# A change to a kernel

A Trainium2 kernel in raw Bass. Each change is traced through the code before it is run; then its result is given, and at the end why.

## The inputs

From the reference program:

~~~python
kernel_name = 'mk_prb_d2_jaxref_r4_91a37f'
~~~

The reference program's inputs, by name, type and shape:

~~~text
L0_attn_x: float32 [1, 4096, 256]
L0_attn_Wq: float32 [1024, 256]
L0_attn_Wk: float32 [1024, 256]
L0_attn_Wv: float32 [1024, 256]
L0_attn_Wo: float32 [256, 1024]
L0_attn_Wg: float32 [16, 256]
L0_attn_Wb: float32 [16, 256]
L0_attn_cq_w: float32 [1024, 1, 4]
L0_attn_cq_b: float32 [1024]
L0_attn_ck_w: float32 [1024, 1, 4]
L0_attn_ck_b: float32 [1024]
L0_attn_cv_w: float32 [1024, 1, 4]
L0_attn_cv_b: float32 [1024]
L0_ffn_router_w: float32 [16, 256]
L0_ffn_router_bias: float32 [16]
L0_ffn_up_proj: float32 [16, 256, 128]
L0_ffn_gate_proj: float32 [16, 256, 128]
L0_ffn_down_proj: float32 [16, 128, 256]
L0_ffn_sh_gate: float32 [256, 256]
L0_ffn_sh_up: float32 [256, 256]
L0_ffn_sh_down: float32 [256, 256]
L1_attn_Wq: float32 [256, 256]
L1_attn_bq: float32 [256]
L1_attn_Wk: float32 [256, 256]
L1_attn_bk: float32 [256]
L1_attn_Wv: float32 [256, 256]
L1_attn_bv: float32 [256]
L1_attn_Wo: float32 [256, 256]
L1_attn_bo: float32 [256]
L1_ffn_router_prob: float32 [4, 512, 4]
L1_ffn_norm_w: float32 [256]
L1_ffn_norm_b: float32 [256]
L1_ffn_q_w: float32 [256, 256]
L1_ffn_q_b: float32 [256]
L1_ffn_k_w: float32 [256, 256]
L1_ffn_k_b: float32 [256]
L1_ffn_v_w: float32 [256, 256]
L1_ffn_v_b: float32 [256]
L1_ffn_o_w: float32 [256, 256]
L1_ffn_o_b: float32 [256]
~~~

## The kernel

This version passes the check below. Parts that the changes do not touch are left out, as marked.

~~~python
from contextlib import ExitStack
import numpy as np
import concourse.bass as bass
from concourse import mybir
F32 = mybir.dt.float32
F16 = mybir.dt.float16
U32 = mybir.dt.uint32
ALU = mybir.AluOpType
ACT = mybir.ActivationFunctionType
AX = mybir.AxisListType
P = 128
T = 4096
# ... lines 13 to 18 left out
NPAIR = H0 * KD // P
C = 64
NCH = T // C
CPB = BLK // C
LEVELS = 6
# ... lines 24 to 37 left out
def shape_constants():
    p = np.arange(P)
    half, s = p // C, p % C
    t = np.arange(C)
    eye = np.eye(P)
    same_head = (half[:, None] == half[None, :]).astype(float)
    running = same_head * (s[:, None] <= s[None, :])
    tri = (s[:, None] <= t[None, :]).astype(float)
    future = np.where(tri > 0, 0.0, -1e30)
    doublings = []
    for n in range(LEVELS):
# ... lines 49 to 58 stand in the diff
    keep = np.zeros((P, KC, EX))
    for e in range(EX):
        for c in range(KC):
            keep[:, c, e] = (c * P + p) < (D >> e)
    parts["keep"] = keep.reshape(P, KC * EX)
    parts.update({
        "ones": np.ones((P, P)),
        "before": (p[:, None] < p[None, :]).astype(float),
        "tile_ends": np.tile(np.arange(NT) * P, (P, 1)).astype(float),
        "experts_up_to": (p[:, None] <= np.arange(NE)[None, :]) * (p[:, None] < NE) * 1.0,
        "slots_before": np.tile((p[:, None] < np.arange(NE)[None, :]) * (p[:, None] < NE) * float(P), (1, NT)),
        "tiles_before": np.repeat((p[:, None] < np.arange(NT)[None, :]) * (p[:, None] < NT) * 1.0, NE, 1),
        "slot_tile": np.tile(np.arange(SLOT_TILES), (P, 1)).astype(float),
# ... lines 72 to 76 left out
    return np.ascontiguousarray(np.concatenate(list(parts.values()), 1).astype(np.float32))
# ... lines 78 to 85 left out
def wait_apart(eng, g, *waits):
    values = [eng.to_reg(value) for _, value in waits]
    eng.wait_ge(g.const_in, 16)
    for (sem, _), value in zip(waits, values):
        eng.wait_ge(sem, value)
def phase_norm_router(nc, g, ctx):
    def sb(name, shape, dt=F32):
        return ctx.enter_context(nc.sbuf_tensor(name, shape, dt))
    def ps(name, shape):
        return ctx.enter_context(nc.psum_tensor(name, shape, F32))
    sems = []
    def sem(name):
        sems.append(ctx.enter_context(nc.semaphore(name)))
        return sems[-1]
# ... lines 100 to 133 left out
    z_gates = sb("z_gates", [P, NCH, 2 * NPAIR])
    log_decay = sb("log_decay", [P, NCH, NPAIR])
    CPT = P // NPAIR
    sums_t = sb("sums_t", [P, NCH // CPT, P])
    z_abs = sb("z_abs", [P, NCH, NPAIR])
    z_exp = sb("z_exp", [P, NCH, NPAIR])
    z_ln = sb("z_ln", [P, NCH, NPAIR])
    b_exp = sb("b_exp", [P, NCH, NPAIR])
# ... lines 142 to 153 left out
        sem(s) for s in ("tile_sum_d", "tile_sum_s", "sum_before_d", "n_tok_d", "n_tok_s", "above_d", "n_tile_d", "n_tile_b_d"))
    last_tile_d, last_tile_s, done_by_d, owner_d, owner_s, slot_mm, picked_d, slot_d, slot_s = (
        sem(s) for s in ("last_tile_d", "last_tile_s", "done_by_d", "owner_d", "owner_s", "slot_mm", "picked_d", "slot_d", "slot_s"))
# ... lines 157 to 161 left out
    def _(sp):
        sp.dma_start(g.const[:], g.const_d[:, 0:EARLY_COLS]).then_inc(g.const_in, 16)
# ... lines 164 to 176 left out
        for q in range(NCH // CPT):
            for h in range(2):
                sp.dma_start(g.sums_d[q * CPT:(q + 1) * CPT, h, :].rearrange("c (n t) -> c n t", t=C),
                             sums_t[:, q, h * C:(h + 1) * C]).then_inc(sums_out, 16)
        sp.wait_ge(rows_out, 16 * NB)
        sp.wait_ge(sums_out, 16 * 2 * (NCH // CPT))
    @block.vector
    def _(dve):
# ... lines 185 to 187 left out
        dve.wait_ge(g.const_in, 16)
# ... lines 189 to 194 left out
        def normalise(i):
# ... lines 196 to 198 left out
            for r in range(G):
                v.tensor_scalar(xn[:, r, :], x_all[:, bass.ds(i * G + r, 1), :].rearrange("p a d -> p (a d)"),
                                mean_var[:, r, 0:1], rstd[:, r:r + 1], ALU.subtract, ALU.mult).then_inc(xn_d, 1)
        def add_bias(i):
            dve.wait_ge(lin_d, i + 1)
            v.tensor_tensor(logits[:], p_logits[:, 0:G * NE].rearrange("p (r e) -> p r e", r=G),
                            spread(router_b[:].unsqueeze(1), [P, G, NE]), ALU.add).then_inc(logit_d, 1)
        def route(i):
# ... lines 207 to 210 left out
            v.tensor_tensor(gap[:], top[:, :, 1], top[:, :, 0], ALU.subtract).then_inc(gap_d, 1)
# ... lines 212 to 216 left out
            v.tensor_scalar(total[:], gap_e[:], 1.0, None, ALU.add).then_inc(wt_d, 1)
# ... lines 218 to 220 left out
            v.tensor_scalar(g.weight[:, bass.ds(i * G, G), 0], share[:], 0.5, None, ALU.mult).then_inc(wt_d, 1)
            dve.wait_ge(wt_d, i * 5 + 4)
            v.tensor_tensor(g.weight[:, bass.ds(i * G, G), 1], g.weight[:, bass.ds(i * G, G), 0], gap_e[:], ALU.mult).then_inc(wt_d, 1)
# ... lines 224 to 237 left out
        v.tensor_tensor(both[:], chosen[0][:], chosen[1][:], ALU.add).then_inc(both_d, 1)
        zg, zb = z_gates[:, :, 0:NPAIR], z_gates[:, :, NPAIR:]
        dve.wait_ge(z_d, NB)
        v.scalar_tensor_tensor(z_abs[:], zg, -1.0, zg, ALU.mult, ALU.max).then_inc(tail_v, 1)
        dve.wait_ge(tail_a, 2)
        v.scalar_tensor_tensor(log_decay[:], zg, 0.0, z_ln[:], ALU.min, ALU.subtract).then_inc(tail_v, 1)
        dve.wait_ge(tail_a, 3)
        v.tensor_scalar(b_exp[:], b_exp[:], 1.0, None, ALU.add).then_inc(tail_v, 1)
        dve.wait_ge(tail_v, 3)
        v.reciprocal(g.beta[:], b_exp[:]).then_inc(tail_v, 1)
        def slots():
# ... lines 249 to 252 left out
            v.tensor_tensor(sum_before[:], late_c("tiles_before")[0:NT, :].rearrange("p (r e) -> p r e", e=NE),
                            spread(tile_sum[:].unsqueeze(1), [NT, NT, NE]), ALU.mult).then_inc(sum_before_d, 1)
# ... lines 255 to 259 left out
            v.tensor_reduce(n_tile[:], above[:], AX.X, ALU.add).then_inc(n_tile_d, 1)
            dve.wait_ge(n_tile_d, 1)
            v.tensor_scalar(n_tile_b[:], late_c("ones")[0:NE, :], n_tile[:], None, ALU.mult).then_inc(n_tile_b_d, 1)
# ... lines 263 to 267 left out
            for k in range(TOPK):
                v.tensor_tensor(picked[k][:], chosen[k][:], p_slot[:].rearrange("p (r e) -> p r e", e=NE), ALU.mult).then_inc(picked_d, 1)
            for k in range(TOPK):
                dve.wait_ge(picked_d, k + 1)
                v.tensor_reduce(slot_f[:, k, :], picked[k][:], AX.X, ALU.add).then_inc(slot_d, 1)
# ... lines 273 to 278 left out
        v.tensor_copy(g.cum[:], p_cum[:].rearrange("p (c n) -> p c n", n=NPAIR)).then_inc(tail_v, 1)
# ... lines 280 to 282 left out
    def _(pool):
        po = nc.gpsimd
        po.memset(g.minus_half[:], -0.5).then_inc(eps_d, 1)
        with looped(nc, pool, NB) as i:
            wait_apart(pool, g, (xn_d, i * G), (mean_d, i * G + G))
            po.tensor_scalar(var_eps[:], mean_var[:, :, 1], EPS, None, ALU.add).then_inc(eps_d, 1)
# ... lines 289 to 294 left out
    def _(act):
        a = nc.scalar
        def stage(i):
# ... lines 298 to 300 left out
            for r in range(G):
                act.wait_ge(xt_d, i * G + (r + 1))
                a.activation(xn_t[:, r], p_xt[r][:, 0:D].rearrange("p (c t) -> p c t", c=KC), ACT.Copy).then_inc(stage_d, 1)
            act.dma_start(g.xn_d[bass.ds(i * BLK, BLK), :].rearrange("(r p) d -> p r d", p=P), xn[:]).then_inc(rows_out, 16)
            act.wait_ge(lin_d, i + 1)
            a.activation(z_gates[:, bass.ds(i * CPB, CPB), :], p_gates[:, 0:CPB * 2 * NPAIR].rearrange("p (c n) -> p c n", c=CPB),
                         ACT.Copy).then_inc(z_d, 1)
        def exponential(i):
            act.wait_ge(gap_d, i + 1)
            a.activation(gap_e[:], gap[:], ACT.Exp).then_inc(gap_e_d, 1)
# ... lines 311 to 316 left out
        a.activation(z_exp[:], z_abs[:], ACT.Exp, scale=-1.0).then_inc(tail_a, 1)
        act.wait_ge(tail_a, 1)
        a.activation(z_ln[:], z_exp[:], ACT.Ln, bias=1.0).then_inc(tail_a, 1)
        a.activation(b_exp[:], z_gates[:, :, NPAIR:], ACT.Exp, scale=-1.0).then_inc(tail_a, 1)
    @block.tensor
    def _(pe):
        te = nc.tensor
        pe.wait_ge(w_in, 48)
        pe.wait_ge(g.const_in, 16)
        def products(i):
# ... lines 327 to 334 left out
            for r in range(G):
# ... lines 336 to 338 left out
                for q in range(P // C):
                    at = (r * (P // C) + q) * 2 * NPAIR
                    for h in range(2):
                        for c in range(KC):
                            last = te.matmul(p_gates[h * C:(h + 1) * C, at:at + 2 * NPAIR], xn_t[:, r, c, q * C:(q + 1) * C],
# ... lines 344 to 372 left out
        for q in range(NCH // CPT):
            last = te.transpose(p_xt[0][:, q * P:(q + 1) * P], g.cum[:, q * CPT:(q + 1) * CPT, :].rearrange("p c n -> p (c n)"), g.c("eye"))
        last.then_inc(rows_d, 1)
def phase_projections(nc, g, ctx):
    def sb(name, shape, dt=F32):
        return ctx.enter_context(nc.sbuf_tensor(name, shape, dt))
    def ps(name):
        return ctx.enter_context(nc.psum_tensor(name, [P, 512], F32))
    sems = []
    def sem(name):
        sems.append(ctx.enter_context(nc.semaphore(name)))
        return sems[-1]
# ... lines 385 to 395 left out
    qkv = sb("qkv", [P, 3, CPB, NPAIR, C])
# ... lines 397 to 400 left out
    conv_in, scaled, cleared, zero_d, slots_out = sem("conv_in"), sem("scaled"), sem("cleared"), sem("zero"), sem("slots_out")
# ... lines 402 to 434 left out
        te = nc.tensor
# ... lines 436 to 451 left out
    def _(act):
# ... lines 453 to 455 left out
        act.wait_ge(scaled, 2)
        def one(b):
            for j in range(PROJ):
# ... lines 459 to 463 left out
                a.activation(raw[:, j % RING, HALO:], p_proj[j % RING][:], ACT.Copy).then_inc(raw_d, 1)
                if SQUARE_AT <= j < NPAIR + SQUARE_AT:
# ... lines 466 to 468 left out
                    a.activation(square[:, k % 2, :].rearrange("p (c t) -> p c t", t=C), qkv[:, KEYS, :, k, :], ACT.Square).then_inc(sq_d, 1)
                if j == INVERT_AT:
# ... lines 471 to 473 left out
                    a.activation(norm[:], norm[:], ACT.Exp, scale=-0.5).then_inc(rec_d, 1)
        blocks(act, one)
    @block.vector
    def _(dve):
        v = nc.vector
        dve.wait_ge(conv_in, 32)
        v.tensor_scalar(conv_w[:, QUERIES], conv_w[:, QUERIES], KD ** -0.5, None, ALU.mult).then_inc(scaled, 1)
        v.tensor_scalar(conv_b[:, QUERIES], conv_b[:, QUERIES], KD ** -0.5, None, ALU.mult).then_inc(scaled, 1)
        dve.wait_ge(scaled, 2)
        def one(b):
            for j in range(PROJ):
# ... lines 485 to 489 left out
                for tap in range(HALO):
# ... lines 491 to 494 left out
                    if tap < HALO - 1:
                        v.scalar_tensor_tensor(rows, cols, w, rows, ALU.mult, ALU.add).then_inc(conv_d, 1)
                    else:
                        chunks = "p (c t) -> p c t"
                        v.scalar_tensor_tensor(qkv[:, n, :, p, :], cols.rearrange(chunks, t=C), w, rows.rearrange(chunks, t=C),
                                               ALU.mult, ALU.add).then_inc(done_d, 1)
# ... lines 501 to 507 left out
    def _(pool):
        po = nc.gpsimd
# ... lines 510 to 512 left out
        def one(b):
            for j in range(PROJ):
# ... lines 515 to 518 left out
                for k in range(2 * (j - INVERT_AT), min(2 * (j - INVERT_AT) + 2, NPAIR)) if j >= INVERT_AT else ():
                    pool.wait_ge(rec_d, b + 1)
                    po.tensor_tensor(qkv[:, KEYS, :, k, :], qkv[:, KEYS, :, k, :], norm[:, k, :].rearrange("p (c t) -> p c t", t=C),
                                     ALU.mult).then_inc(key_d, 1)
        blocks(pool, one)
def phase_delta(nc, g, ctx):
    def sb(name, shape, dt=F32):
        return ctx.enter_context(nc.sbuf_tensor(name, shape, dt))
    def ps(name):
        return ctx.enter_context(nc.psum_tensor(name, [P, NPAIR, C], F32))
    sems = []
    def sem(name):
        sems.append(ctx.enter_context(nc.semaphore("d_" + name)))
        return sems[-1]
    def sem2(name):
        return [sem(f"{name}{x}") for x in range(2)]
    W = [P, NPAIR, C]
    NL = LEVELS - 1
# ... lines 537 to 543 stand in the diff
    rel = sb("rel", [P, 4, NPAIR, C + 1])
    upper = [sb(f"upper{x}", W) for x in range(2)]
    k_g = sb("k_g", [P, 4, NPAIR, C])
# ... lines 547 to 552 stand in the diff
    resid = sb("resid", W)
    u = sb("u", W)
    u_dec = sb("u_dec", W)
    state = sb("state", W)
    state_dec = sb("state_dec", W)
    o_t = sb("o_t", [P, 2, NPAIR, C])
    rows = sb("rows", [P, 2, D])
    place = sb("place", [P, 2, TOPK], U32)
    p_pre = [ps(f"pd_pre{x}") for x in range(2)]
    p_low = [ps(f"pd_low{x}") for x in range(2)]
    p_a, p_b = ps("pd_a"), ps("pd_b")
    loaded = [sem(f"loaded{r}") for r in range(4)]
    rows_in = [sem(f"rows_in{r}") for r in range(2)]
# ... lines 566 to 571 stand in the diff
    diff_d, min_d, grow_d, rel_d, relb_d, qg_d, kg_d = (sem2(s) for s in ("diff", "min", "grow", "rel", "relb", "qg", "kg"))
    kk_d, qk_d, upper_d, att_d, off_d, inv1_d, row_d, rows_d = (sem2(s) for s in ("kk", "qk", "upper", "att", "off", "inv1", "row", "rows"))
    half_d, step_d, lowmm_d, lowc_d, upmm_d, up_d = (sem2(s) for s in ("half", "step", "lowmm", "lowc", "upmm", "up"))
    g.used_sems = sems
    def heads():
        for p in range(NPAIR):
            for h in range(2):
                yield p, slice(h * C, (h + 1) * C)
    def per_pair(t, c):
        return spread(t[:, bass.ds(c, 1), :].rearrange("p a n -> p (a n)").unsqueeze(2), W)
    def over_pairs(ap):
        return spread(ap.unsqueeze(1), W)
    class Couple:
        def __init__(self, eng, c, odd, uses):
            keep = (lambda value: value) if isinstance(c, int) else eng.to_reg
            self.c, self.first = c, isinstance(c, int) and c < 2
            self.now, self.last = keep(c + 1), keep(c)
            self.level = [keep(c * NL + n) for n in range(NL + 1)]
            self.chunk = [c * 2 + x for x in range(2)]
# ... lines 591 to 605 left out
            mid = Couple(engine, i * 2 + 2, 0, i + 2)
            late = Couple(engine, i * 2 + 3, 1, i + 2)
            one(Couple(engine, i * 2 + 1, 1, i + 1), mid, late)
            one(mid, late, Couple(engine, i * 2 + 4, 0, i + 3))
        for it in range(2 * TRIPS + 1, LAST + 1):
            one(fixed(engine, it), fixed(engine, it + 1), fixed(engine, it + 2))
    block = ctx.enter_context(nc.Block())
    @block.sync
    def _(sp):
        sp.dma_start(wo[:], g.given["wo_t"].rearrange("(n p) d -> p n d", p=P)).then_inc(wo_in, 16)
# ... lines 616 to 622 stand in the diff
                sp.dma_start(dst[:, r].rearrange("p n t -> p (n t)"), src).then_inc(loaded[r], 16)
        def load_rows(n):
            if not n.first:
                sp.wait_ge(scattered[n.odd], n.emptied)
            sp.dma_start(rows[:, n.odd, :], g.xn_d[bass.ds(n.c * P, P), :]).then_inc(rows_in[n.odd], 16)
        for x in range(2):
            load(fixed(sp, 0), x)
        load_rows(fixed(sp, 0))
        def one(post, pre, ahead):
            if ahead is None:
                return
# ... lines 634 to 639 stand in the diff
        for r in range(2):
            sp.wait_ge(scattered[r], (LAST + 1) // 2 * 32)
    @block.tensor
    def _(pe):
        te = nc.tensor
        def each(out, lhs, rhs):
            for p, hs in heads():
                last = te.matmul(out[hs, p, :], lhs(p, hs), rhs(p, hs), start=True, stop=True)
            return last
        def eye(p, hs):
            return g.c("eye_c")[hs, :]
        def of(buffer, r=None):
            if r is None:
                return lambda p, hs: buffer[hs, p, :]
            return lambda p, hs: buffer[hs, r, p, :]
        def keys_keys(n, x):
            r = n.ring[x]
            wait_apart(pe, g, (loaded[r], n.loads), (up_d[x], n.level[0]))
            each(p_pre[x], of(k_t, r), of(k_t, r)).then_inc(kk_d[x], 1)
        def keys_queries(n, x):
            r = n.ring[x]
            each(p_low[x], of(k_t, r), of(q_t, r)).then_inc(qk_d[x], 1)
# ... lines 662 to 681 stand in the diff
            each(p_pre[x], of(step[x]), of(inv[x])).then_inc(upmm_d[x], 1)
        def residual(n, x):
            r = n.ring[x]
            wait_apart(pe, g, (kg_d[x], n.now), (ocp_d, n.begun[x]), (state_d, n.ended[x]))
            for p, hs in heads():
                te.matmul(p_a[hs, p, :], v_t[hs, r, p, :], g.c("eye_c")[hs, :], start=True, stop=False)
                last = te.matmul(p_a[hs, p, :], k_g[hs, r, p, :], state[hs, p, :], start=False, stop=True)
            last.then_inc(res_d, 1)
        def updates(n, x):
            wait_apart(pe, g, (tok_d, n.last), (up_d[x], n.level[NL]), (ress_d, n.ended[x]))
            each(p_b, of(inv_fin, n.ring[x]), of(resid)).then_inc(w_d, 1)
        def outputs(n, x):
            r = n.ring[x]
            wait_apart(pe, g, (qg_d[x], n.now), (att_d[x], n.now), (u_d, n.ended[x]))
            for p, hs in heads():
                te.matmul(p_a[hs, p, :], state[hs, p, :], q_t[hs, r, p, :], start=True, stop=False)
                last = te.matmul(p_a[hs, p, :], u[hs, p, :], qk[hs, r, p, :], start=False, stop=True)
            last.then_inc(o_d, 1)
        def new_state(n, x):
            wait_apart(pe, g, (rows_d[x], n.now), (udec_d, n.ended[x]))
            each(p_b, of(k_row, n.ring[x]), of(u_dec)).then_inc(new_d, 1)
        def project(n, pairs):
            out = p_b[:].rearrange("p n t -> p (n t)")
            if pairs[0] == 0:
                wait_apart(pe, g, (wo_in, 16), (state_d, n.stated[1]), (ocp_d, n.ended[1]))
            for p in pairs:
                for x in range(2):
                    last = te.matmul(out[x * C:(x + 1) * C, 0:D], o_t[:, x, p, :], wo[:, p, :], start=p == 0, stop=p == NPAIR - 1)
            if pairs[-1] == NPAIR - 1:
                last.then_inc(proj_d, 1)
        def one(post, pre, ahead):
# ... lines 713 to 715 left out
                residual(post, 0)
            if pre is not None:
                keys_keys(pre, 1)
                keys_queries(pre, 0)
                key_rows(pre, 0)
            if post is not None:
                updates(post, 0)
            if pre is not None:
                keys_queries(pre, 1)
                key_rows(pre, 1)
# ... lines 726 to 737 stand in the diff
            for k in range(1, NL):
                if pre is not None:
                    for x in range(2):
                        low(pre, x, k)
                        up(pre, x, k)
                    half(pre, 0, k + 1)
                if post is not None and k <= 3:
                    (updates, outputs, new_state)[k - 1](post, 1)
                if pre is not None:
                    half(pre, 1, k + 1)
            if post is not None:
                project(post, range(0, NPAIR // 2))
            if pre is not None:
                up(pre, 0, NL)
            if post is not None:
# ... lines 753 to 758 stand in the diff
        a = nc.scalar
        act.wait_ge(cleared, 2)
        def grown(n, x):
            r = n.ring[x]
            if not n.first:
                act.wait_ge(sdec_d, n.older[x])
# ... lines 765 to 771 stand in the diff
                act.wait_ge(att_d[x], n.before)
                act.wait_ge(relb_d[x], n.before)
                act.wait_ge(udec_d, n.older[x])
            act.wait_ge(min_d[x], n.now)
            a.activation(rel[:, r, :, 1:], diff[x][:], ACT.Exp).then_inc(rel_d[x], 1)
        def keep_residual(n, x):
            act.wait_ge(res_d, n.ended[x])
            a.activation(resid[:], p_a[:], ACT.Copy).then_inc(ress_d, 1)
        def keep_rows(n, x):
            if not n.first:
                act.wait_ge(new_d, n.older[x])
            act.wait_ge(row_d[x], n.now)
            a.activation(k_row[:, n.ring[x]], p_pre[x][:], ACT.Copy).then_inc(rows_d[x], 1)
        def keep_outputs(n, x):
# ... lines 786 to 794 stand in the diff
            if pre is not None:
                keep_rows(pre, 0)
# ... lines 797 to 813 stand in the diff
                    related(ahead, x)
            if post is not None:
                act.wait_ge(proj_d, post.now)
                a.activation(g.attn_tok[:, bass.ds(post.c, 1), :].rearrange("p a d -> p (a d)"),
                             p_b[:].rearrange("p n t -> p (n t)")[:, 0:D], ACT.Copy).then_inc(tok_d, 1)
        for x in range(2):
            grown(fixed(act, 0), x)
            related(fixed(act, 0), x)
        couples(act, one)
    @block.vector
# ... lines 824 to 835 stand in the diff
                dve.wait_ge(res_d, n.older[x])
            dve.wait_ge(grow_d[x], n.now)
# ... lines 838 to 843 stand in the diff
            r = n.ring[x]
            if not n.first:
                dve.wait_ge(o_d, n.older[x])
            dve.wait_ge(rel_d[x], n.now)
            dve.wait_ge(qk_d[x], n.now)
            v.tensor_tensor(qk[:, r], p_low[x][:], rel[:, r, :, 1:], ALU.mult).then_inc(att_d[x], 1)
        def take_updates(n, x):
            dve.wait_ge(udec_d, n.begun[x])
            dve.wait_ge(w_d, n.ended[x])
            v.tensor_tensor(u[:], p_b[:], per_pair(g.beta, n.chunk[x]), ALU.mult).then_inc(u_d, 1)
        def take_state(n, x):
            dve.wait_ge(sdec_d, n.ended[x])
            dve.wait_ge(new_d, n.ended[x])
            v.tensor_tensor(state[:], state_dec[:], p_b[:], ALU.add).then_inc(state_d, 1)
# ... lines 858 to 863 stand in the diff
            else:
                dve.wait_ge(up_d[x], n.level[k - 1])
            if k == NL and not n.first:
                dve.wait_ge(w_d, n.older[x])
            dve.wait_ge(upmm_d[x], n.level[k])
            v.tensor_tensor(inv[x][:] if k < NL else inv_fin[:, n.ring[x]], inv[x][:], p_pre[x][:], ALU.add).then_inc(up_d[x], 1)
        def one(post, pre, ahead):
            if pre is not None:
                take_upper(pre, 0)
                take_upper(pre, 1)
                attention(pre, 0)
            if post is not None:
                take_updates(post, 0)
            if pre is not None:
                attention(pre, 1)
            if post is not None:
                take_state(post, 0)
            if pre is not None:
                mask_step(pre, 0, 1)
                mask_step(pre, 1, 1)
# ... lines 884 to 889 stand in the diff
                    mask_step(pre, 0, k + 1)
                if post is not None and k in (1, 3):
                    (take_updates if k == 1 else take_state)(post, 1)
                if pre is not None:
                    mask_step(pre, 1, k + 1)
            if ahead is not None:
                decays(ahead, 1)
            if pre is not None:
                for x in range(2):
                    add_up(pre, x, NL)
        for x in range(2):
            decays(fixed(dve, 0), x)
        couples(dve, one)
    @block.gpsimd
    def _(pool):
        po = nc.gpsimd
# ... lines 906 to 911 stand in the diff
        def scale_rel(n, x):
            pool.wait_ge(half_d[x], n.level[0])
            pool.wait_ge(rel_d[x], n.now)
            po.tensor_tensor(upper[x][:], rel[:, n.ring[x], :, 0:C], per_pair(g.beta, n.chunk[x]), ALU.mult).then_inc(relb_d[x], 1)
        def first_inverse(n, x):
            pool.wait_ge(up_d[x], n.level[0])
            pool.wait_ge(upper_d[x], n.now)
# ... lines 919 to 924 stand in the diff
        def grow_queries(n, x):
            r = n.ring[x]
            pool.wait_ge(grow_d[x], n.now)
            pool.wait_ge(qk_d[x], n.now)
            po.tensor_tensor(q_t[:, r], q_t[:, r], grow[:, r, :, 1:], ALU.mult).then_inc(qg_d[x], 1)
        def scatter(n):
            if not n.first:
                pool.wait_ge(scattered[n.odd], n.emptied)
            po.tensor_copy(place[:, n.odd, :], g.slot[:, bass.ds(n.c, 1), :].rearrange("p a k -> p (a k)")).then_inc(place_d, 1)
            wait_apart(pool, g, (place_d, n.now), (rows_in[n.odd], n.filled))
            for k in range(TOPK):
                po.indirect_dma_start(g.slots_d[:, :], bass.IndirectOffsetOnAxis(ap=place[:, n.odd, k:k + 1], axis=0),
                                      rows[:, n.odd, :], None).then_inc(scattered[n.odd], 16)
        def one(post, pre, ahead):
# ... lines 939 to 948 stand in the diff
            if post is not None:
                decay_state(post, 1)
                decay_updates(post, 1)
                scatter(post)
            if ahead is not None:
                for x in range(2):
                    scale_rel(ahead, x)
        for x in range(2):
            scale_rel(fixed(pool, 0), x)
        couples(pool, one)
def phase_experts(nc, g, ctx):
    def sb(name, shape, dt=F32):
        return ctx.enter_context(nc.sbuf_tensor(name, shape, dt))
    sems = []
    def sem(name):
        sems.append(ctx.enter_context(nc.semaphore("e_" + name)))
        return sems[-1]
# ... lines 966 to 986 left out
        sem(n) for n in ("xt", "xtc", "gu", "tanh", "silu", "glu", "ht", "htc", "dn", "y"))
# ... lines 988 to 993 left out
    def _(sp):
# ... lines 995 to 1001 left out
        for c in range(KC):
            for half, w in ((slice(0, HID), "gate_p"), (slice(HID, 2 * HID), "up_w")):
                pieces.append((gate_up[:, c, :, half], g.given[w][:, c * P:(c + 1) * P, :].rearrange("e p h -> p e h")))
# ... lines 1005 to 1017 left out
        te = nc.tensor
# ... lines 1019 to 1077 left out
    def _(act):
# ... lines 1079 to 1086 left out
        def one(x, gu, h, dn):
            if x is not None:
# ... lines 1089 to 1091 left out
                a.activation(x_t[:, x % 2], p_x[x % 2][:, 0:D].rearrange("p (c t) -> p c t", c=KC), ACT.Copy).then_inc(xtc_d, 1)
# ... lines 1093 to 1097 left out
            if dn is not None:
# ... lines 1099 to 1101 left out
                a.activation(y[:, dn % RING, :], p_y[dn % 2][:, 0:D], ACT.Copy).then_inc(y_d, 1)
        staged(one)
    @block.vector
    def _(dve):
        v = nc.vector
        def shared_glu(n):
# ... lines 1108 to 1111 left out
            v.scalar_tensor_tensor(sh_act[:, u, :], sh_act[:, u, :], 1.0, p_gate[u][:], ALU.add, ALU.mult).then_inc(ssilu_d, 1)
            dve.wait_ge(ssilu_d, n + 1)
            v.tensor_tensor(sh_hid[:, b % 2, u, :], sh_act[:, u, :], p_up[u][:], ALU.mult).then_inc(sglu_d, 1)
        def shared_add(b):
            for q in range(2):
                dve.wait_ge(sout_d, b * 2 + q + 1)
                kept = g.attn_tok[:, b * SUB + 2 * q:b * SUB + 2 * q + 2, :]
                v.scalar_tensor_tensor(kept, p_out[q][:].rearrange("p (s d) -> p s d", s=2), 0.5, kept, ALU.mult, ALU.add).then_inc(sadd_d, 1)
# ... lines 1120 to 1126 left out
        def one(x, gu, h, dn):
            if gu is not None:
                act_n = act_h[:, gu % 2, :]
                dve.wait_ge(tanh_d, gu + 1)
                v.scalar_tensor_tensor(act_n, act_n, 1.0, p_gu[gu % 2][:, 0:HID], ALU.add, ALU.mult).then_inc(silu_d, 1)
# ... lines 1132 to 1134 left out
                v.tensor_tensor(hidden[:, gu % 2, :], act_n, p_gu[gu % 2][:, HID:2 * HID], ALU.mult).then_inc(glu_d, 1)
# ... lines 1136 to 1141 left out
def phase_second_norm(nc, g, ctx):
    def sb(name, shape, dt=F32):
        return ctx.enter_context(nc.sbuf_tensor(name, shape, dt))
    def ps(name):
        return ctx.enter_context(nc.psum_tensor(name, [P, 512], F32))
    sems = []
    def sem(name):
        sems.append(ctx.enter_context(nc.semaphore("s_" + name)))
        return sems[-1]
# ... lines 1151 to 1190 left out
    half_d, routed_d, x1_d, st1_d, mv1_d, ve1_d, rs1_d, xn1_d, st2_d, mv2_d, ve2_d, rs2_d, z_d = (
        sem(n) for n in ("half", "routed", "x1", "st1", "mv1", "ve1", "rs1", "xn1", "st2", "mv2", "ve2", "rs2", "z"))
    xnt_d, xns_d, zt_d, zs_d, kv_d, q_d, qk_d, v_d = (sem(n) for n in ("xnt", "xns", "zt", "zs", "kv", "q", "qk", "v"))
    kpre_d, vone_d, kmin_d, kexp_d, kf_d, sum_d, acc_d, qmin_d, qmax_d, qexp_d, qf_d = (
        sem(n) for n in ("kpre", "vone", "kmin", "kexp", "kf", "sum", "acc", "qmin", "qmax", "qexp", "qf"))
# ... lines 1196 to 1220 left out
    def _(sp):
# ... lines 1222 to 1230 left out
        def load(n):
            sp.wait_ge(half_d, n.free)
# ... lines 1233 to 1253 left out
    def _(pool):
        po = nc.gpsimd
# ... lines 1256 to 1266 left out
        def root(a, n, mv_d, ve_d, rs_d, used_d):
            r = a.r
            wait_apart(pool, g, (used_d, a.free), (mv_d, a.t + 1))
            po.tensor_scalar(var_eps[:, r, n:n + 1], mean_var[:, r, n, 1:2], EPS, None, ALU.add).then_inc(ve_d, 1)
            pool.wait_ge(ve_d, a.t + 1)
            po.tensor_tensor(rstd[:, r, n:n + 1], var_eps[:, r, n:n + 1], g.minus_half[:], ALU.pow).then_inc(rs_d, 1)
        def add_base(a):
            pool.wait_ge(base_out[a.r], a.uses * 16)
            pool.wait_ge(xn1_d, a.t + 1)
            po.tensor_tensor(base[:, a.r, :], x1[:, a.r, :], xn1[:, a.r, :], ALU.add).then_inc(base_d, 1)
        def query_features(c):
# ... lines 1278 to 1280 left out
            po.tensor_tensor(q_feat[:, c.r], q_max[:, c.r], q_min[:, c.r], ALU.add).then_inc(qf_d, 1)
        def remainders(d):
            pool.wait_ge(lo_d, d.free)
            pool.wait_ge(hi_d, d.t + 1)
            po.tensor_tensor(qk_rest[:, d.r], qk_f[:, d.r], qk_parts[:, d.r, 0], ALU.subtract).then_inc(rest_d, 1)
# ... lines 1286 to 1299 left out
    def _(pe):
        te = nc.tensor
# ... lines 1302 to 1341 left out
        def sums(d):
# ... lines 1343 to 1348 left out
        def one(ahead, a, b, c, d):
            if d is not None:
                sums(d)
# ... lines 1352 to 1360 left out
    def _(act):
        a_ = nc.scalar
        act.wait_ge(ready, READY)
        def key_exp(n):
            act.wait_ge(kmin_d, n.t + 1)
            a_.activation(k_min[:, n.r, :], k_min[:, n.r, :], ACT.Exp).then_inc(kexp_d, 1)
        def query_exp(n):
            act.wait_ge(qmin_d, n.t * KC + KC)
            a_.activation(q_min[:, n.r], q_min[:, n.r], ACT.Exp).then_inc(qexp_d, 1)
        def keep_turned(b):
# ... lines 1371 to 1373 left out
            a_.activation(xn1_t[:, r], p_xn[:, 0:D].rearrange("p (c t) -> p c t", c=KC), ACT.Copy).then_inc(xns_d, 1)
# ... lines 1375 to 1379 left out
        def high(n):
# ... lines 1381 to 1388 left out
            a_.activation(qk_parts[:, r, 0], qk_f[:, r], ACT.Copy).then_inc(hi_d, 1)
        def low(d):
            act.wait_ge(rest_d, d.t + 1)
            a_.activation(qk_parts[:, d.r, 1], qk_rest[:, d.r], ACT.Copy).then_inc(lo_d, 1)
# ... lines 1393 to 1405 left out
    def _(dve):
# ... lines 1407 to 1410 left out
        for n in range(2):
            for c in range(KC):
                for e in range(EX):
                    v.tensor_scalar(norm_t[:, n, c, e * TILES:(e + 1) * TILES], spread(keep[:, c, e:e + 1], [P, TILES]),
                                    norm_wb[:, c, n:n + 1], None, ALU.mult).then_inc(ready, 1)
        v.tensor_scalar(qk_b[:], qk_b[:], QK_SCALE, None, ALU.mult).then_inc(ready, 1)
        v.memset(g.kv_sum[:], 0.0).then_inc(acc_d, 1)
        def residual(a):
# ... lines 1419 to 1421 left out
            v.tensor_tensor(x1[:, r, :], x_in[:, r, :], g.attn_tok[:, bass.ds(t, 1), :].rearrange("p a d -> p (a d)"), ALU.add).then_inc(half_d, 1)
            dve.wait_ge(routed_in[r], a.uses * 32 + 32)
            for k, (done, ready) in enumerate(((half_d, routed_d), (routed_d, x1_d))):
                dve.wait_ge(done, t + 1)
                v.scalar_tensor_tensor(x1[:, r, :], share[:, r, k, :], g.weight[:, bass.ds(t, 1), k], x1[:, r, :], ALU.mult, ALU.add).then_inc(ready, 1)
# ... lines 1427 to 1430 left out
        def normed(a):
# ... lines 1432 to 1434 left out
            v.tensor_scalar(xn1[:, r, :], x1[:, r, :], mean_var[:, r, 0, 0:1], rstd[:, r, 0:1], ALU.subtract, ALU.mult).then_inc(xn1_d, 1)
# ... lines 1436 to 1439 left out
        def nested(a):
# ... lines 1441 to 1443 left out
            v.tensor_scalar(z[:, r, :], xn1[:, r, :], mean_var[:, r, 1, 0:1], rstd[:, r, 1:2], ALU.subtract, ALU.mult).then_inc(z_d, 1)
        def keys_values(n):
# ... lines 1446 to 1449 left out
            v.tensor_tensor(k_pre[:, r, :], p_kv[:, 0:D], kv_b[:, 0:D], ALU.add).then_inc(kpre_d, 1)
            v.tensor_tensor(v_ones[:, r, :, 0:P], p_kv[:, D:].rearrange("p (c t) -> p c t", c=KC),
                            kv_b[:, D:].rearrange("p (c t) -> p c t", c=KC), ALU.add).then_inc(vone_d, 1)
            dve.wait_ge(kpre_d, t + 1)
            v.tensor_scalar(k_min[:, r, :], k_pre[:, r, :], 0.0, None, ALU.min).then_inc(kmin_d, 1)
        def queries(n):
# ... lines 1456 to 1458 left out
            for c in range(KC):
                v.tensor_scalar(q_min[:, r, c, :], p_q[:, c * P:(c + 1) * P], q_b[:, c:c + 1], 0.0, ALU.add, ALU.min).then_inc(qmin_d, 1)
                v.tensor_scalar(q_max[:, r, c, :], p_q[:, c * P:(c + 1) * P], q_b[:, c:c + 1], 0.0, ALU.add, ALU.max).then_inc(qmax_d, 1)
            dve.wait_ge(kexp_d, t + 1)
            v.scalar_tensor_tensor(k_feat[:, r, :], k_pre[:, r, :], 0.0, k_min[:, r, :], ALU.max, ALU.add).then_inc(kf_d, 1)
        def values(n):
            t = n.t
            dve.wait_ge(v_d, t + 1)
            v.tensor_tensor(g.v_one[:, bass.ds(t, 1), :, 0:3:2, :].rearrange("p a n h d -> p (a n) h d"),
                            p_v[:, 0:D].rearrange("p (n h d) -> p n h d", h=2, d=DF), v_b[:].rearrange("p (n h d) -> p n h d", h=2, d=DF),
                            ALU.add).then_inc(vout_d, 1)
        def sums(d):
# ... lines 1471 to 1473 left out
            v.tensor_tensor(g.kv_sum[:].rearrange("p c n -> p (c n)"), g.kv_sum[:].rearrange("p c n -> p (c n)"),
                            p_sum[:, 0:KC * (P + 1)], ALU.add).then_inc(acc_d, 1)
        def one(ahead, a, b, c, d):
            if a is not None:
                residual(a)
            if d is not None:
                sums(d)
# ... lines 1481 to 1491 left out
def phase_attention(nc, g, ctx):
    def sb(name, shape, dt=F32):
        return ctx.enter_context(nc.sbuf_tensor(name, shape, dt))
    sems = []
    def sem(name):
        sems.append(ctx.enter_context(nc.semaphore("a_" + name)))
        return sems[-1]
# ... lines 1499 to 1550 left out
        sem(n) for n in ("s", "exp", "pv", "mm", "red", "max", "neg", "row", "rowc"))
    o_d, num_d, inv_d, attn_d = sem("o"), sem("num"), sem("inv"), sem("attn")
    lq_in, base_in, dens_d, dene_d, denr_d, nums_d, lin_d, fin_d, bb_d, out_d, out_out = (
        sem(n) for n in ("lq_in", "base_in", "dens", "dene", "denr", "nums", "lin", "fin", "bb", "out", "out_out"))
# ... lines 1555 to 1607 left out
    def _(pool):
        po = nc.gpsimd
# ... lines 1610 to 1616 left out
        for b in range(NB):
            e = b * EX // NB
            m = D >> e
            for c in range(KC):
                po.tensor_scalar(nest_ob[:, c, b, 0:m], nest_o[:, c, 0:m], keep[:, c, e:e + 1], None, ALU.mult).then_inc(ready, 1)
            po.tensor_tensor(bias_b[:, b, 0:m], bias[:, 0:m], nest_b[:, 0:m], ALU.add).then_inc(ready, 1)
            if m < D:
                po.tensor_copy(bias_b[:, b, m:], bias[:, m:]).then_inc(ready, 1)
        for c in range(KC):
            po.tensor_tensor(kv_block[:, c, :], g.kv_sum[:, c, 0:P], g.c("head_block"), ALU.mult).then_inc(ready, 1)
            po.tensor_scalar(ks_block[:, c, :], g.c("head_block"), g.kv_sum[:, c, P:], None, ALU.mult).then_inc(ready, 1)
        pool.wait_ge(ready, READY)
        def normalise(n, p):
            for hh in range(2):
# ... lines 1631 to 1634 left out
                po.tensor_tensor(attn[at:at + DF, c, :], o_num[DEN[hh], :], o_inv[DEN[hh], :], ALU.mult).then_inc(attn_d, 1)
        def one(b, before):
            for p in range(HP):
                if p == 0:
# ... lines 1639 to 1642 left out
                    po.tensor_tensor(base[:], base[:], spread(bias_b[:, bass.ds(b, 1), :], [P, SUB, D]), ALU.add).then_inc(bb_d, 1)
# ... lines 1644 to 1651 left out
        te = nc.tensor
# ... lines 1653 to 1754 left out
    def _(act):
        a = nc.scalar
        def copy_rows(n, p):
            act.wait_ge(row_d, n + 1)
            for hh in range(2):
                a.activation(queries[ROW:KR, p, hh, :], p_f[ROW_AT[hh]:ROW_AT[hh] + 1, :], ACT.Copy).then_inc(rowc_d, 1)
        copy_rows(0, 0)
        def take_nums(n):
            act.wait_ge(attn_d, n * 2)
            act.wait_ge(o_d, n + 1)
            for hh in range(2):
                a.activation(o_num[DEN[hh], :], o_raw[NUM[hh], :], ACT.Copy).then_inc(num_d, 1)
        def one(b, before):
            for p in range(HP):
                n = b * HP + p
                for j in range(NKT):
                    act.wait_ge(pv_d, n * NKT + (j - 1) if before is not None or p > 0 or j > 0 else 0)
                    act.wait_ge(s_d, n * NKT + (j + 1))
                    a.activation(prob[:, j % 2], p_s[j % 2][:], ACT.Exp, scale=SCORE_SCALE).then_inc(exp_d, 1)
# ... lines 1774 to 1782 left out
    def _(dve):
# ... lines 1784 to 1788 left out
        def max_end(n):
# ... lines 1790 to 1793 left out
            v.tensor_scalar(neg_max[:], row_max[:], -1.0 / MAX_ROW, None, ALU.mult).then_inc(neg_d, 1)
# ... lines 1795 to 1801 left out
        def add_base(b, s):
# ... lines 1803 to 1806 left out
            v.tensor_tensor(out[:, s, :], p_f[:, 0:D], base[:, s, :], ALU.add).then_inc(out_d, 1)
# ... lines 1808 to 1812 left out
        def one(b, before):
            for p in range(HP):
# ... lines 1815 to 1821 left out
                for j in range(NKT):
# ... lines 1823 to 1832 left out
                    if p == 1 and j - 1 in DENS_AT:
# ... lines 1834 to 1837 left out
                        v.tensor_scalar(den[:, c, :], p_f[:], 1e-6, None, ALU.add).then_inc(dene_d, 1)
# ... lines 1839 to 1843 left out
                    if p == 3 and j - 1 in NUMS_AT:
# ... lines 1845 to 1849 left out
                        v.tensor_tensor(lin[:, c, :], p_f[:], den[:, c, :], ALU.mult).then_inc(lin_d, 1)
        blocks(dve, one)
        last = NB * HP - 1
# ... lines 1853 to 1866 left out
def build(nc, shapes):
# ... lines 1868 to 1871 left out
    g.chunks_d = {n: nc.dram_tensor(f"{n}_d", (NCH, P, NPAIR * C), F32, kind="Internal").ap() for n in "kqv"}
    g.sums_d = nc.dram_tensor("sums_d", (NCH, 2, NPAIR * C), F32, kind="Internal").ap()
# ... lines 1874 to 1879 left out
    with ExitStack() as whole:
        def sb(name, shape, dt=F32):
            return whole.enter_context(nc.sbuf_tensor(name, shape, dt))
# ... lines 1883 to 1887 left out
        g.beta = sb("beta", [P, NCH, NPAIR])
        g.cum = sb("cum", [P, NCH, NPAIR])
# ... lines 1890 to 1894 left out
        g.const_in = whole.enter_context(nc.semaphore("const_in"))
        rows = "(c p) n -> p c n"
        with ExitStack() as until_sum:
            def sb3(name, shape):
                return until_sum.enter_context(nc.sbuf_tensor(name, shape, F32))
# ... lines 1900 to 1964 left out
~~~

## The check

Each version is built for the chip and then run in the instruction-level simulator with its race detector on. The run must end, and the outputs must be finite and agree with the reference within bounds. A version can fail by a data race, a semaphore race, a deadlock, NaN or inf, wrong values, a read of memory that it has not written, or a refusal by the build. The simulator fills memory that was never written with NaN and refuses most reads of bytes that still belong to an earlier tile.

## Change 1, to the kernel above

~~~diff
--- before.py
+++ after.py
@@ -49,10 +49,12 @@
         w = 1 << n
         doublings.append((s[:, None] // (2 * w) == t[None, :] // (2 * w)) * (s[:, None] % (2 * w) >= w) * (t[None, :] % (2 * w) < w) * -1.0)
     couples = (s[:, None] // 2 == t[None, :] // 2) * (s[:, None] % 2 < 1) * (t[None, :] % 2 >= 1) * 1.0
+    couples_low = (s[:, None] // 2 == t[None, :] // 2) * (s[:, None] % 2 >= 1) * (t[None, :] % 2 < 1) * -1.0
     eye_c = (s[:, None] == t[None, :]).astype(float)
     parts = {
         "eye": eye, "same_head": same_head, "running": running, "future": future,
         "couples": couples, "doublings": np.concatenate(doublings[1:], 1), "eye_c": eye_c,
+        "couples_low": couples_low, "previous": (p[:, None] == p[None, :] - 1).astype(float),
         "iota": np.tile(np.arange(NE), (P, 1)).astype(float),
         "head_block": (p[:, None] // DL == p[None, :] // DL).astype(float),
     }
@@ -537,7 +539,8 @@
     LOADS = 5
     LAST = NCH // 2 - 1
     TRIPS = (LAST - 3) // 2
-    k_t, q_t, v_t, sums = (sb(n, [P, 4, NPAIR, C]) for n in ("k_t", "q_t", "v_t", "sums"))
+    k_t, q_t, v_t = (sb(n, [P, 4, NPAIR, C]) for n in ("k_t", "q_t", "v_t"))
+    sums = sb("sums", [P, 2, NPAIR, C])
     wo = sb("wo", [P, NPAIR, D])
     diff = [sb(f"diff{x}", W) for x in range(2)]
     grow = sb("grow", [P, 4, NPAIR, C + 1])
@@ -547,6 +550,8 @@
     qk = sb("qk", [P, 4, NPAIR, C])
     inv = [sb(f"inv{x}", W) for x in range(2)]
     inv_low = [sb(f"inv_low{x}", W) for x in range(2)]
+    low_1 = [sb(f"low_1{x}", W) for x in range(2)]
+    beta_before = sb("beta_before", [P, NCH, NPAIR])
     step = [sb(f"step{x}", W) for x in range(2)]
     inv_fin = sb("inv_fin", [P, 4, NPAIR, C])
     k_row = sb("k_row", [P, 4, NPAIR, C])
@@ -566,6 +571,8 @@
     scattered = [sem(f"scattered{r}") for r in range(2)]
     place_d = sem("place")
     wo_in, cleared = sem("wo_in"), sem("cleared")
+    shifted_d, beta_d = sem("shifted"), sem("beta")
+    pairs_d, scaled_d = sem2("pairs"), sem2("scaled")
     res_d, ress_d, w_d, u_d, udec_d, o_d, ocp_d = (sem(s) for s in ("res", "ress", "w", "u", "udec", "o", "ocp"))
     new_d, sdec_d, state_d = (sem(s) for s in ("new", "sdec", "state"))
     proj_d, tok_d = sem("proj"), sem("tok")
@@ -616,7 +623,7 @@
         def load(n, x):
             r, m = n.ring[x], n.chunk[x]
             for h in range(2):
-                sp.dma_start(sums[h * C:(h + 1) * C, r].rearrange("p n t -> p (n t)"),
+                sp.dma_start(sums[h * C:(h + 1) * C, x].rearrange("p n t -> p (n t)"),
                              spread(g.sums_d[bass.ds(m, 1), h, :], [C, NPAIR * C])).then_inc(loaded[r], 16)
             for name, dst in (("k", k_t), ("q", q_t), ("v", v_t)):
                 src = g.chunks_d[name][bass.ds(m, 1)].rearrange("a p n -> p (a n)")
@@ -634,6 +641,9 @@
             for x in range(2):
                 if post is not None:
                     sp.wait_ge(o_d, post.ended[x])
+                if pre is not None:
+                    sp.wait_ge(diff_d[x], pre.now)
+                    sp.wait_ge(grow_d[x], pre.now)
                 load(ahead, x)
             load_rows(ahead)
         couples(sp, one)
@@ -662,20 +672,16 @@
         def key_rows(n, x):
             wait_apart(pe, g, (upper_d[x], n.now))
             each(p_pre[x], of(k_t, n.ring[x]), eye).then_inc(row_d[x], 1)
-        def first_low(n, x):
-            wait_apart(pe, g, (att_d[x], n.now), (inv1_d[x], n.now))
-            for p, hs in heads():
-                last = te.matmul(p_low[x][hs, p, :], inv[x][hs, p, :], g.c("eye_c")[hs, :], start=p == 0, stop=False, skip_group_check=True)
-            last.then_inc(lowmm_d[x], 1)
         def half(n, x, k):
             freed = (rows_d[x], n.now) if k == 1 else (up_d[x], n.level[k - 1])
             wait_apart(pe, g, freed, (lowc_d[x], n.level[k]))
-            each(p_pre[x], of(upper[x]), of(inv_low[x])).then_inc(half_d[x], 1)
+            each(p_pre[x], of(upper[x]), of(low_1[x] if k == 1 else inv_low[x])).then_inc(half_d[x], 1)
         def low(n, x, k):
             wait_apart(pe, g, (step_d[x], n.level[k]))
             for p, hs in heads():
-                last = te.matmul(p_low[x][hs, p, :], inv[x][hs, p, :], step[x][hs, p, :], start=False, stop=k == NL - 1, skip_group_check=True)
-            last.then_inc(lowmm_d[x], 1)
+                last = te.matmul(p_low[x][hs, p, :], inv[x][hs, p, :], step[x][hs, p, :], start=k == 1 and p == 0, stop=k == NL - 1,
+                                 skip_group_check=True)
+            last.then_inc(lowmm_d[x], 2 if k == 1 else 1)
         def up(n, x, k):
             if k == NL:
                 wait_apart(pe, g, (step_d[x], n.level[k]))
@@ -726,12 +732,10 @@
             if post is not None:
                 outputs(post, 0)
             if pre is not None:
-                first_low(pre, 0)
+                half(pre, 0, 1)
             if post is not None:
                 new_state(post, 0)
             if pre is not None:
-                first_low(pre, 1)
-                half(pre, 0, 1)
                 half(pre, 1, 1)
             if post is not None:
                 residual(post, 1)
@@ -753,6 +757,9 @@
                 project(post, range(NPAIR // 2, NPAIR))
             if pre is not None:
                 up(pre, 1, NL)
+        pe.wait_ge(g.const_in, 16)
+        te.matmul(p_a[:].rearrange("p n t -> p (n t)"), g.c("previous"), g.beta[:].rearrange("p c n -> p (c n)"), start=True, stop=True).then_inc(shifted_d, 1)
+        pe.wait_ge(beta_d, 1)
         couples(pe, one)
     @block.scalar
     def _(act):
@@ -765,7 +772,7 @@
                 act.wait_ge(kg_d[x], n.before)
                 act.wait_ge(qg_d[x], n.before)
             act.wait_ge(loaded[r], n.loads)
-            a.activation(grow[:, r, :, 1:], sums[:, r], ACT.Exp).then_inc(grow_d[x], 1)
+            a.activation(grow[:, r, :, 1:], sums[:, x], ACT.Exp).then_inc(grow_d[x], 1)
         def related(n, x):
             r = n.ring[x]
             if not n.first:
@@ -786,9 +793,6 @@
             act.wait_ge(proj_d, n.last)
             act.wait_ge(o_d, n.ended[x])
             a.activation(o_t[:, x], p_a[:], ACT.Copy).then_inc(ocp_d, 1)
-        def keep_low(n, x, k):
-            act.wait_ge(lowmm_d[x], n.level[k + 1])
-            a.activation(inv_low[x][:], p_low[x][:], ACT.Copy).then_inc(lowc_d[x], 1)
         def one(post, pre, ahead):
             if post is not None:
                 keep_residual(post, 0)
@@ -797,17 +801,9 @@
                 keep_rows(pre, 1)
             if post is not None:
                 keep_outputs(post, 0)
-            if pre is not None:
-                keep_low(pre, 0, 0)
-                keep_low(pre, 1, 0)
             if post is not None:
                 keep_residual(post, 1)
-            for k in range(1, NL):
-                if pre is not None:
-                    for x in range(2):
-                        keep_low(pre, x, k)
-                if post is not None and k == 2:
-                    keep_outputs(post, 1)
+                keep_outputs(post, 1)
             if ahead is not None:
                 for x in range(2):
                     grown(ahead, x)
@@ -824,12 +820,14 @@
     def _(dve):
         v = nc.vector
         v.memset(state[:], 0.0).then_inc(state_d, 1)
+        dve.wait_ge(shifted_d, 1)
+        v.tensor_copy(beta_before[:], p_a[:].rearrange("p n t -> p (n t)").rearrange("p (c n) -> p c n", n=NPAIR)).then_inc(beta_d, 1)
         masks = g.c("doublings").rearrange("p (n t) -> p n t", n=NL)
         def decays(n, x):
             r = n.ring[x]
             dve.wait_ge(rel_d[x], n.last)
             dve.wait_ge(loaded[r], n.loads)
-            v.tensor_tensor(diff[x][:], sums[:, r], per_pair(g.cum, n.chunk[x]), ALU.subtract).then_inc(diff_d[x], 1)
+            v.tensor_tensor(diff[x][:], sums[:, x], per_pair(g.cum, n.chunk[x]), ALU.subtract).then_inc(diff_d[x], 1)
             dve.wait_ge(diff_d[x], n.now)
             v.tensor_tensor(diff[x][:], diff[x][:], over_pairs(g.c("future")), ALU.min).then_inc(min_d[x], 1)
             if not n.first:
@@ -838,6 +836,7 @@
             v.scalar_tensor_tensor(k_g[:, r], k_t[:, r], -1.0, grow[:, r, :, 0:C], ALU.mult, ALU.mult).then_inc(kg_d[x], 1)
         def take_upper(n, x):
             dve.wait_ge(kk_d[x], n.now)
+            v.tensor_tensor(low_1[x][:], p_pre[x][:], over_pairs(g.c("couples_low")), ALU.mult).then_inc(pairs_d[x], 1)
             dve.wait_ge(relb_d[x], n.now)
             v.tensor_tensor(upper[x][:], p_pre[x][:], upper[x][:], ALU.mult).then_inc(upper_d[x], 1)
         def attention(n, x):
@@ -858,6 +857,9 @@
         def mask_step(n, x, k):
             dve.wait_ge(half_d[x], n.level[k])
             v.tensor_tensor(step[x][:], p_pre[x][:], over_pairs(masks[:, k - 1, :]), ALU.mult).then_inc(step_d[x], 1)
+        def add_low(n, x, k):
+            dve.wait_ge(lowmm_d[x], n.level[k + 1])
+            v.tensor_tensor(inv_low[x][:], low_1[x][:], p_low[x][:], ALU.add).then_inc(lowc_d[x], 1)
         def add_up(n, x, k):
             if k == 1:
                 dve.wait_ge(inv1_d[x], n.now)
@@ -884,6 +886,7 @@
             for k in range(1, NL):
                 if pre is not None:
                     for x in range(2):
+                        add_low(pre, x, k)
                         add_up(pre, x, k)
                     if k == NL - 1 and ahead is not None:
                         decays(ahead, 0)
@@ -906,6 +909,7 @@
         po.memset(grow[:], 1.0).then_inc(cleared, 1)
         po.memset(rel[:], 0.0).then_inc(cleared, 1)
         pool.wait_ge(cleared, 2)
+        pool.wait_ge(beta_d, 1)
         def decay_state(n, x):
             pool.wait_ge(state_d, n.ended[x])
             po.tensor_tensor(state_dec[:], state[:], spread(grow[:, n.ring[x], :, C:C + 1], W), ALU.mult).then_inc(sdec_d, 1)
@@ -919,6 +923,11 @@
             po.tensor_tensor(inv[x][:], upper[x][:], over_pairs(g.c("couples")), ALU.mult).then_inc(off_d[x], 1)
             pool.wait_ge(off_d[x], n.now)
             po.tensor_tensor(inv[x][:], over_pairs(g.c("eye_c")), inv[x][:], ALU.subtract).then_inc(inv1_d[x], 1)
+        def first_low(n, x):
+            pool.wait_ge(pairs_d[x], n.now)
+            po.tensor_tensor(low_1[x][:], low_1[x][:], per_pair(beta_before, n.chunk[x]), ALU.mult).then_inc(scaled_d[x], 1)
+            pool.wait_ge(scaled_d[x], n.now)
+            po.tensor_tensor(low_1[x][:], over_pairs(g.c("eye_c")), low_1[x][:], ALU.add).then_inc(lowc_d[x], 1)
         def decay_updates(n, x):
             pool.wait_ge(u_d, n.ended[x])
             po.tensor_tensor(u_dec[:], u[:], spread(rel[:, n.ring[x], :, C:C + 1], W), ALU.mult).then_inc(udec_d, 1)
@@ -939,10 +948,13 @@
             if post is not None:
                 decay_state(post, 0)
             if pre is not None:
+                first_low(pre, 0)
+                first_low(pre, 1)
+            if post is not None:
+                decay_updates(post, 0)
+            if pre is not None:
                 first_inverse(pre, 0)
                 first_inverse(pre, 1)
-            if post is not None:
-                decay_updates(post, 0)
             if pre is not None:
                 grow_queries(pre, 0)
                 grow_queries(pre, 1)
~~~

### Trace

1. Hunks in order.
   - Constants: adds `couples_low` (64 columns) and `previous` (128 columns).
   - Buffers: `sums` goes from 4 slots to 2; `low_1` (two of shape W) and `beta_before` [P, NCH, NPAIR] are new.
   - Semaphores: `shifted_d`, `beta_d`, `pairs_d`, `scaled_d`.
   - Sync: sums land in slot `x`; waits on `diff_d[x]` and `grow_d[x]` at `pre.now` are added.
   - PE: `first_low` is removed together with its waits on `att_d` and `inv1_d`; `half` at k=1 reads `low_1`; `low` starts the group at k=1 and increments by 2; `half(pre, 0, 1)` moves; a prologue matmul goes into `p_a`.
   - ACT: `grown` reads slot `x`; all `keep_low` calls go; `keep_outputs(post, 1)` is now unconditional under `post`.
   - DVE: prologue copy to `beta_before`; `decays` reads slot `x`; `take_upper` writes `low_1`; `add_low` writes `inv_low`.
   - Pool: waits on `beta_d`; a new `first_low` runs before `decay_updates` and `first_inverse`.

2. The two-slot `sums`. Can the load for couple c+1 overwrite slot x while couple c is still read? The readers are DVE `diff[x] = sums[:, x] - cum`, which increments `diff_d[x]`, and ACT `grown`, which increments `grow_d[x]`. Each increments once per couple. For couple 1, sync waits on both at `pre.now` = 1, met by the prologue calls for couple 0. For couple 10 it waits on 10, met by couple 9. `loaded[r]` still receives five DMAs per use, matching `LOADS = 5`. Both readers precede the overwrite.

3. `beta_before`. The matmul gives out[m] = sum over p of previous[p, m]·beta[p] = beta[m-1]. The free size is NCH·NPAIR with NCH = 4096/64 = 64 = C, so it fills exactly the shape of `p_a`. Row 64 receives beta[63] from the other half, but s = 0 is even and `couples_low` is zero there. PE waits `beta_d` before reusing `p_a`, and Pool waits `beta_d` before reading. The copy is made by DVE, which may read PSUM.

4. Values of `low_1`. The old first level was the transpose of `inv` = eye − upper·couples. At t = s+1, `rel[..., 0:C]` holds exp(sum[s] − cum[s]) = 1, so that entry is −kk·beta[s]. Its transpose at odd s', t' = s'−1 is −kk·beta[s'−1]. The new code forms kk·(−1)·beta_before[s'] + eye, with kk symmetric. The two agree.

5. Counts, NL = 5. `lowmm_d`: `low(1)` adds 2 and k = 2, 3, 4 add 1 each, total 5 per couple. `add_low(k)` waits c·5+k+1: 2, 3, 4, 5 for couple 0. `lowc_d`: Pool adds 1 and DVE adds 4, total 5; `half(k)` waits c·5+k. No wait uses lowmm = c·5+1. The Trainium skill states that compute semaphores increment by 1, which leaves a small doubt over the increment of 2; the arithmetic itself is consistent.

6. Can Pool and DVE increments of `lowc_d[x]` exchange places? Pool's increment for c+1 needs `pairs_d` c+1, hence `kk_d`, hence `up_d` = 5(c+1), hence `upmm_d`, `step_d`, `half(5)` and finally `lowc_d` = 5c+5. The increments are ordered.

7. PSUM group in `p_low`. At k=1, p=0, both halves carry start; they lie in different quadrants, so each clears its own bits over the bank. Later pairs find clear bits and overwrite, and k = 2..4 accumulate. This is the former scheme with its start moved. `add_low` reads a partial sum, then the next `low(k+1)` waits `step_d`, which descends from `half(k+1)`, which waits `lowc_d`. That read is ordered before the next write.

8. The waits removed with PE `first_low` were `(att_d[x], n.now), (inv1_d[x], n.now)`. First, `att_d`: can `low(1)` overwrite `p_low` before `attention` has read it? `low(1)` waits `step_d` = 5c+1 from `mask_step(pre, x, 1)`, which comes after `attention` on DVE. The skill calls VectorE strict FIFO and says a next op does not start until the pipe empties, so the later increment follows the read. That wait is covered.

9. Now `inv1_d`. `low(n, x, 1)` reads `inv[x]` as stationary operand, and `up(n, x, 1)` reads `inv[x]` as moving operand. The writer for this couple is Pool `first_inverse`: `inv[x] = upper*couples` (`off_d`), then `inv[x] = eye_c - inv[x]` (`inv1_d`). Which wait on PE now orders the read after the second write? The chain backwards from `low(1)`:
   - `wait_apart(pe, g, (step_d[x], n.level[k]))`
   - `mask_step`: `dve.wait_ge(half_d[x], n.level[k])`
   - `half(1)`: `(rows_d[x], n.now)` and `(lowc_d[x], 5c+1)`
   - `lowc_d` = 5c+1: Pool `first_low`, which waits `pairs_d` and `scaled_d`
   - `rows_d`: ACT, from `row_d`, from `upper_d`.
   
   None of these is `inv1_d`. Pool's `first_low` for both x stands ahead of `first_inverse` on its queue, so its increment says nothing about the inverse.

10. Could an indirect route exist? The only printed waiter of `inv1_d` left is `add_up` at k==1 on DVE, and it runs after `add_low(pre, x, 1)`, which itself waits `lowmm_d` from the very `low(1)` in question. PE between `half` and `low(1)` has `residual(post, 1)`: it waits `kg_d`, `ocp_d` and `state_d`. The last leads to `take_state(post, 0)`, `new_state(post, 0)`, `udec_d`, i.e. `decay_updates(post, 0)`, which the change puts before `first_inverse`. `att_d` descends from `rel_d` and `qk_d` only. With `post` None, in couple 0, not even that route is present. DVE queue order up to `mask_step` contains no wait on an inverse either. The printed bodies of `low`, `half` and `mask_step` are complete.

11. Couple 0 by hand: Pool finishes `first_low` for 0 and 1, so `lowc_d[x]` = 1. PE runs `half(0,1)` and `half(1,1)`; DVE raises `step_d[0]` to 1; PE starts `low(0, 0, 1)`. Pool meanwhile still owes two elementwise ops on `inv[0]`, then two on `inv[1]`. Nothing holds PE back. In a middle couple, say 10, the same read may take couple 9's `inv` or the intermediate product. The Pool write and the PE read are unordered in every couple; an early read in couple 0 would also meet unwritten bytes.

12. Remaining places. `low_1` is rewritten by `take_upper(c+1)` after `kk_d`, beyond every reader of couple c. ACT's `keep_outputs(post, 1)` waits `o_d` from `outputs(post, 1)`, which needs `u_d` from DVE at k = 1; DVE reaches that without needing ACT's later work, so no cycle appears. Space changes by −2 slots of `sums`, +2 of `low_1`, + `beta_before` and 768 bytes of constants; the total cannot be formed.

13. Weighing: the missing order on `inv[x]` between Pool `first_inverse` and PE `low(1)`/`up(1)` exists on every schedule as an unordered pair. NaN or an unwritten read would be a timing-dependent consequence of it. The increment by 2 is a lesser doubt about the build. The forecast is a data race on `inv[x]` reported in the first couple.

Verdict before the run: it fails with a data race (chance of passing: 6 in 100).

### Result

The version failed with a data race.

~~~text
RaceCondition: Single-core race (core 0)
READ(inv0) without proper synchronization with prior op WRITE(inv0) which is Pool instruction #496, but this READ is only synchronized with Pool instructions through #495.
Prior Instruction I-9942 :  PL TensorTensor wait:S[d_upper0]>=1 out=[dt.float32@inv0_set:[[512, 128], [1, 512]]] in=[dt.float32@upper0_set:[[512, 128], [1, 512]], dt.float32@const_set+448:[[1240, 128], [0, 8], [1, 64]]] op=AluOpType.mult  update:S[d_off0]++1
Current Instruction I-3160 :  PE Matmult wait:S[d_step0]>=R[PE_val_1_3156] out=[dt.float32@pd_low0_set:[[512, 64], [1, 64]]] in=[dt.float32@step0_set:[[512, 64], [1, 64]], dt.float32@inv0_set:[[512, 64], [1, 64]]] start_tensor_calc=True stop_tensor_calc=False tile_size=(64, 64) tile_position=(0, 0) 
~~~

## Trying a fix

Steps 9 to 11 already found this fault. Pool instruction #496, the multiply with `d_off0`, and the `inv1_d` subtraction after it write `inv0`; PE I-3160 is `low` at k = 1, waiting only on `d_step0`. PE must again wait for `inv1_d[x]` at `n.now`, and `low` also precedes `up`.

~~~diff
--- before.py
+++ after.py
@@ -678,5 +678,6 @@
             each(p_pre[x], of(upper[x]), of(low_1[x] if k == 1 else inv_low[x])).then_inc(half_d[x], 1)
         def low(n, x, k):
-            wait_apart(pe, g, (step_d[x], n.level[k]))
+            inverted = ((inv1_d[x], n.now),) if k == 1 else ()
+            wait_apart(pe, g, (step_d[x], n.level[k]), *inverted)
             for p, hs in heads():
                 last = te.matmul(p_low[x][hs, p, :], inv[x][hs, p, :], step[x][hs, p, :], start=k == 1 and p == 0, stop=k == NL - 1,
~~~

`inv1_d[x]` rises once per couple after both Pool writes, so `n.now` orders them before `low(1)` and the following `up(1)`. No cycle appears: `first_inverse` needs `upper_d`, the earlier `up_d` and, through Pool's queue, the `updates(post, 0)` that PE has already issued. No count or space changes. The remaining risk is a second fault hidden behind the first, in the double increment of `lowmm_d` or the moved waits. Chance of passing: 86 in 100.

The patched version passed the check.

The run confirms that the `inv1_d` wait closes the race and that it hid no second fault; the patched version was not run on a chip. The patch cures the fault and keeps the change. It takes away only the unordered run of `low(1)` beside Pool's `first_inverse`, which is the race itself; what stands behind `low(1)` on PE's queue is held with it. A wait on `inv1_d` in `mask_step` at k == 1 would also be carried by `step_d`, untested.

## Why change 1 failed

The rule is the check's own: a read must be synchronised with the prior write. The Trainium skill's overview agrees that engines run independently and meet only through semaphores.

Before the change, PE's own `first_low` waited on `inv1_d`, and PE's queue put `low` and `up` behind it. The hazard is there on a chip too: nothing orders the two, so PE could read `inv[x]` unwritten in the first couple, and an old or half-built inverse later (not run).

The trace in hindsight. Step 9 decided it, by walking back from `low(1)` and finding `inv1_d` nowhere; step 10 closed the indirect routes. One clause of step 10 is false: "`att_d` descends from `rel_d` and `qk_d` only". DVE's `attention` also has `dve.wait_ge(o_d, n.older[x])` under `if not n.first`, that is from couple 2 on. That wait concerns an older couple's outputs, so it opens no route from this couple's inverse.

Step 8 takes "a next op does not start until the pipe empties" as holding for every op, which is too wide: the Trainium skill's VectorE page adds that a next op that is not held starts earlier. Its finding on `att_d` agrees with the patched version, which passes without that wait.

Recounted, step 5 holds: 2+1+1+1 = 5 on `lowmm_d`, 1+4 = 5 on `lowc_d`. Its doubt about an increment of 2 is settled for the check only, since the patched version keeps it. The doubt about space closes the same way, because the repair adds no buffer.

To carry over. When a change deletes an instruction, list every wait that went with it. Then check that each later access which relied on such a wait, on that engine or on an engine that waits for its later increments, is still ordered by another wait or an explicit drain, directly or through a chain of waits.
